# A change to a kernel

A Trainium2 kernel in raw Bass. Each change is traced through the code before it is run; then its result is given, and at the end why.

## The kernel

This version passes the check below. Lines that stand in the diff are not repeated here, as marked.

~~~python
import concourse.bass as bass
import numpy as np
from concourse import mybir
from contextlib import ExitStack
P = 128
BATCH = 2048
TILES = BATCH // P
D = 128
TABLES = 26
SLOTS = TABLES + 1
PAD = 32
NG = SLOTS - 1
HALF = SLOTS // 2
PAIRS = SLOTS * (SLOTS - 1) // 2
# ... lines 15 to 40 stand in the diff
def folded_pairs():
    out = []
    for e in range(HALF, HALF + PAIRS):
        r, c = e // NG, e % NG
        if c >= HALF - r:
            out.append((HALF - r, c + 1))
        else:
            out.append((HALF + r, HALF + 1 + r + c))
    return out
def build(nc, table, rows_in, hot_ids, hot_tables, bottom_t, w1, b1, w2, row_vecs, out):
# ... lines 51 to 61 stand in the diff
        def ps(name, shape, dt=fp32):
            return ctx.enter_context(nc.psum_tensor(name, shape, dt))
# ... lines 64 to 80 stand in the diff
        fill_mask = sb("fill_mask", [P, HALF - 1, HALF - 1])
        ZT = [sb(f"ZT{s}", [P, len(CHUNKS), 2, P]) for s in range(2)]
        w1_sb = sb("w1_sb", [P, len(CHUNKS) + 1, N1])
        w2_sb = sb("w2_sb", [P, C1, N2])
        b1_sb = sb("b1_sb", [P, C1])
        vec_sb = sb("vec_sb", [P, 2, N2])
# ... lines 87 to 106 stand in the diff
        mask_ones = sem("mask_ones")
        mask_ready = sem("mask_ready")
        rows_counted = sem("rows_counted")
        rows_wide = sem("rows_wide")
        pads_zero = sem("pads_zero")
        part0 = sem("part0")
        part1 = sem("part1")
        rest = sem("rest")
# ... lines 115 to 122 stand in the diff
        z_ready = sem("z_ready")
        folded_high = sem("folded_high")
        folded_all = sem("folded_all")
        zt_full = sem("zt_full")
        zt_moved = sem("zt_moved")
        h1_full = sem("h1_full")
        h1_moved = sem("h1_moved")
        h2_full = sem("h2_full")
        h2_moved = sem("h2_moved")
        prod_done = sem("prod_done")
        y_out = sem("y_out")
        block = ctx.enter_context(nc.Block())
# ... lines 135 to 175 stand in the diff
        @block.gpsimd
        def _(pool):
            pool.memset(ident[:], 0.0).then_inc(ident_zero, 1)
            pool.wait_ge(ident_zero, 1)
            pool.affine_select(out=ident[:], in_=ident[:], compare_op=ALU.not_equal, fill=1.0, base=0,
                               pattern=[[-1, P]], channel_multiplier=1).then_inc(ident_ready, 1)
            pool.iota(row_number[:], pattern=[[ROWS, HC_MAX]], base=0, channel_multiplier=1
                      ).then_inc(rows_counted, 1)
            pool.memset(fill_mask[:], 1.0).then_inc(mask_ones, 1)
            pool.wait_ge(mask_ones, 1)
            pool.affine_select(out=fill_mask[:], in_=fill_mask[:], compare_op=ALU.is_ge, fill=0.0,
# ... lines 187 to 346 stand in the diff
                dve.wait_ge(folded_high, t + 1)
                first = PAD * (HALF - 1) + HALF + 1 + PAD + 1
                low = Z[:].rearrange("p g f -> p (g f)")[:, first:first + (PAD + 1) * (HALF - 1)]
                dve.copy_predicated(folded[:, 1:HALF, 0:HALF - 1], fill_mask[:].bitcast(i32),
# ... lines 351 to 510 stand in the diff
    from concourse import mybir as _mybir
    from concourse.bass_utils import run_bass_kernel_spmd as _run
    tables = [_np.asarray(inputs[f"tbl_{f}"]) for f in range(TABLES)]
    hot, rest = pick([t.shape[0] for t in tables])
    ids = _np.asarray(inputs["ids"])
# ... lines 516 to 534 stand in the diff
        "b1": _np.asarray(inputs["b_top1"]).reshape(C1, P).T,
# ... lines 536 to 542 stand in the diff
        a = _np.ascontiguousarray(a)
        arrays[f"in_{name}_dram"] = a
        dram[name] = nc.dram_tensor(f"in_{name}_dram", a.shape, _mybir.dt.from_np(a.dtype), kind="ExternalInput").ap()
    out = nc.dram_tensor("out_0_dram", (P, TILES), _mybir.dt.float32, kind="ExternalOutput").ap()
    build(nc, dram["table"], dram["rows"], dram["hot_ids"], [dram[f"hot{u}"] for u in range(HOT)],
          dram["bottom_t"], dram["w1"], dram["b1"], dram["w2"], dram["vecs"], out)
    r = _run(nc, [arrays], core_ids=[0])
    return _np.asarray(r.results[0]["out_0_dram"]).reshape(BATCH, 1)
~~~

## The check

Each version is built for the chip and then run in the instruction-level simulator with its race detector on. The run must end, and the outputs must be finite and agree with the reference within bounds. A version can fail by a data race, a semaphore race, a deadlock, NaN or inf, wrong values, a read of memory that it has not written, or a refusal by the build. The simulator fills memory that was never written with NaN and refuses most reads of bytes that still belong to an earlier tile. The race detector takes semaphore waits and drains, with what follows from them, as order. Queue order serves between TensorE's matmuls and transposes, except in the row-tile case below; on another engine it does not order a compute instruction's write after an earlier compute instruction's read, whatever the distance. It also counts as data races, when nothing orders them, two engines on one PSUM bank and 32-partition quadrant, reads included; two matmuls from different row tiles of one tiling mode into one bank and quadrant; and two Pool instructions in which different Q7 cores both read or both write the same 16 partitions, the cores being counted from each operand's start partition. A wait on an engine's compute instruction covers its earlier compute instructions. Most reads of SBUF or PSUM bytes last written under another tensor's name are refused, padding included.

## Change 1, to the kernel above

~~~diff
--- before.py
+++ after.py
@@ -15,26 +15,41 @@
 N1, N2 = 512, 256
 C1 = N1 // P
 PARTS = 3
-HOT = 6
-GATHERED = TABLES - HOT
+ALWAYS = 16
+SOMETIMES = 4
+HOT = TABLES - ALWAYS
+HOT_BASE = HOT - SOMETIMES
 FOUR = 4
-UNITS = GATHERED // FOUR
 BLOCKS = P // PAD
-BOTTOM_SLOT = GATHERED
-HOT_SLOT = GATHERED + 1
+TILE_COLUMNS = BLOCKS * (1 + ALWAYS // FOUR)
+BOTTOM_SLOT = ALWAYS + SOMETIMES
 ROWS = 125
-RING = 10
-QUAD = 4
-WIDE = QUAD * P
-HALF_WIDE = WIDE // 2
-STAGES = 3
+RING = 7
+XTILES = 4
+WIDE = 2 * P
+STAGES = 4
+PIECES = 4
 GROUPS_PER_BANK = 16
 CHUNKS = [min(P, PAIRS - P * c) for c in range(-(-PAIRS // P))]
+GROUPS = TILES // 2
+HOTS = [HOT_BASE, HOT, HOT, HOT_BASE, HOT, HOT, HOT_BASE, HOT]
+FIRST = [sum(HOTS[:n]) for n in range(GROUPS + 1)]
+LOOKUPS = [(n, u) for n in range(GROUPS) for u in range(HOTS[n])]
+UNITS = []
+for _t in range(TILES):
+    if HOTS[_t // 2] == HOT_BASE:
+        UNITS.append((_t, None))
+    UNITS += [(_t, _j) for _j in range(BLOCKS)]
+UNITS_OF = {b: [n for n, (t, j) in enumerate(UNITS) if BLOCKS * t + (j or 0) == b] for b in range(TILES * BLOCKS)}
+JOBS = [(2 * m, 2 * m + 1) for m in range(GROUPS - 1)] + [(TILES - 2,), (TILES - 1,)]
+JOB_OF = {t: (g, tiles.index(t)) for g, tiles in enumerate(JOBS) for t in tiles}
+def hot_slot(u):
+    return BOTTOM_SLOT + 1 + u if u < HOT_BASE else ALWAYS + u - HOT_BASE
 def pick(rows):
     order = sorted(range(TABLES), key=lambda f: (rows[f], f))
-    return sorted(order[:HOT], key=lambda f: (rows[f], f)), sorted(order[HOT:])
+    return order[:HOT], sorted(order[HOT:])
 def features(hot, gathered):
-    return [1 + f for f in gathered] + [0] + [1 + f for f in hot]
+    return [1 + f for f in gathered + hot[HOT_BASE:]] + [0] + [1 + f for f in hot[:HOT_BASE]]
 def pair_row(a, b):
     f, g = min(a, b), max(a, b)
     return f * SLOTS - f * (f + 1) // 2 + g - f - 1
@@ -51,11 +66,12 @@
     fp32, bf16, i16, i32 = mybir.dt.float32, mybir.dt.bfloat16, mybir.dt.int16, mybir.dt.int32
     ALU = mybir.AluOpType
     ACT = mybir.ActivationFunctionType
-    HC = [t.shape[0] // ROWS for t in hot_tables]
+    HC = [t.shape[1] // D for t in hot_tables]
     HC_MAX = max(HC)
-    assert all(ROWS * c == t.shape[0] for c, t in zip(HC, hot_tables))
-    QUADS = TILES // QUAD
-    COLUMNS = TILES * UNITS * BLOCKS
+    PIECE = [(0, c // 2, c) for c in HC]
+    PIECE_MAX = max(max(b - a, c - b) for a, b, c in PIECE)
+    PRODUCTS = [[PARTS * sum(HC[:u]) for u in range(h + 1)] for h in HOTS]
+    SLICES = PIECES * BLOCKS * 2
     with ExitStack() as ctx:
         def sb(name, shape, dt=fp32):
             return ctx.enter_context(nc.sbuf_tensor(name, shape, dt))
@@ -64,17 +80,16 @@
         def sem(name):
             return ctx.enter_context(nc.semaphore(name))
         ident = sb("ident", [P, P])
-        rows_sb = sb("rows_sb", [P, COLUMNS + UNITS * BLOCKS], i32)
-        idx = rows_sb[:, 0:COLUMNS]
+        rows_sb = sb("rows_sb", [P, (TILES + 1) * TILE_COLUMNS], i32)
+        idx = rows_sb[:, 0:TILES * TILE_COLUMNS]
         X = sb("X", [P, RING, BLOCKS, D])
-        XT = [sb(f"XT{s}", [P, P, PAD]) for s in range(2)]
-        ids_wide = [sb(f"ids_wide{s}", [ROWS, HOT, WIDE], i16) for s in range(2)]
+        XT = sb("XT", [P, XTILES, P, SLOTS])
+        ids_wide = sb("ids_wide", [ROWS, HOT, WIDE], i16)
         row_number = sb("row_number", [P, HC_MAX], i16)
-        row_wide = sb("row_wide", [P, HC_MAX, HALF_WIDE], i16)
-        stage = [sb(f"stage{s}", [ROWS, HC_MAX * D]) for s in range(STAGES)]
+        row_wide = sb("row_wide", [P, HC_MAX, WIDE], i16)
+        stage = [sb(f"stage{s}", [ROWS, PIECE_MAX * D]) for s in range(STAGES)]
         tab = [sb(f"tab{u}", [ROWS, PARTS, HC[u] * D], bf16) for u in range(HOT)]
         onehot = [sb(f"onehot{s}", [ROWS, HC_MAX, WIDE], bf16) for s in range(2)]
-        hotT = [sb(f"hotT{s}", [P, HOT, WIDE]) for s in range(2)]
         bottomT = sb("bottomT", [P, TILES, P])
         Z = sb("Z", [P, NG, PAD])
         folded = sb("folded", [P, HALF + 1, NG])
@@ -87,20 +102,21 @@
         h1T = sb("h1T", [P, C1, 2 * P])
         h2 = sb("h2", [P, N2])
         y = sb("y", [P, TILES])
-        xt_ps = [ps(f"xt_ps{b}", [P, P, FOUR]) for b in range(2)]
+        xt_ps = [ps(f"xt_ps{b}", [P, 512]) for b in range(2)]
         gram_ps = ps("gram_ps", [P, 2, 512])
-        hot_ps = ps("hot_ps", [P, WIDE])
-        zt_ps = ps("zt_ps", [P, 512])
-        h1_ps = ps("h1_ps", [P, 2, 2 * P])
-        h2_ps = ps("h2_ps", [P, 512])
+        hot_ps = [ps(f"hot_ps{b}", [P, 512]) for b in range(2)]
+        zh_ps = ps("zh_ps", [P, 512])
+        h1_ps = ps("h1_ps", [P, 512])
         rows_loaded = sem("rows_loaded")
         idx_ready = sem("idx_ready")
         gathered = [sem(f"gathered{g}") for g in range(RING)]
-        hot_ids_in = [sem(f"hot_ids_in{s}") for s in range(2)]
+        ids_low_in = sem("ids_low_in")
+        ids_high_in = sem("ids_high_in")
         stage_in = [sem(f"stage_in{s}") for s in range(STAGES)]
         bottom_in = sem("bottom_in")
         w1_in = sem("w1_in")
         w2_in = sem("w2_in")
+        b1_in = sem("b1_in")
         vecs_in = sem("vecs_in")
         ident_zero = sem("ident_zero")
         ident_ready = sem("ident_ready")
@@ -115,8 +131,8 @@
         part2 = sem("part2")
         onehot_ready = sem("onehot_ready")
         hot_full = sem("hot_full")
-        hot_moved = sem("hot_moved")
-        placed = sem("placed")
+        hot_placed = sem("hot_placed")
+        bottom_placed = sem("bottom_placed")
         xt_full = sem("xt_full")
         xt_moved = [sem(f"xt_moved{b}") for b in range(2)]
         gram_full = sem("gram_full")
@@ -135,41 +151,59 @@
         def wait(eng, s, value):
             if value > 0:
                 eng.wait_ge(s, value)
-        def moved_before(b, n):
-            return (n + 1 - b) // 2
-        def lookups_ended(t):
-            n, tt = t // QUAD + 1, t % QUAD
-            if n == QUADS:
-                return {}
-            return {at: HOT * n + u for at, u in ((1, 0), (3, 1)) if tt == 0} | {
-                at: HOT * n + u for at, u in ((1, 2),) if tt == 1} | {
-                at: HOT * n + u for at, u in ((0, 3), (2, 4)) if tt == 2} | {
-                at: HOT * n + u for at, u in ((1, 5),) if tt == 3}
+        def zt_bank(t):
+            return zh_ps if t < TILES - 1 else xt_ps[0]
+        def h1_bank(g, c):
+            if g < len(JOBS) - 1:
+                return h1_ps[:, 2 * P * (c % 2):2 * P * (c % 2) + P * len(JOBS[g])]
+            return (h1_ps, xt_ps[1], hot_ps[0], hot_ps[1])[c][:, 0:P]
+        def ended(b):
+            n = b // (2 * BLOCKS) + 1
+            if n == GROUPS:
+                return []
+            per_block = PIECES * (b % (2 * BLOCKS))
+            low = PRODUCTS[n][-1] * per_block // SLICES
+            high = PRODUCTS[n][-1] * (per_block + PIECES) // SLICES
+            return [FIRST[n] + u for u in range(HOTS[n]) if low < PRODUCTS[n][u + 1] <= high]
         @block.sync
         def _(sp):
-            def load_hot_ids(n):
-                wait(sp, onehot_ready, 2 * HOT * (n - 1))
-                sp.dma_start(ids_wide[n % 2][:], hot_ids[n:n + 1, :, :].to_broadcast([ROWS, HOT, WIDE])
-                             ).then_inc(hot_ids_in[n % 2], 16)
-            def load_table(u):
-                wait(sp, part2, u - STAGES + 1)
-                sp.dma_start(stage[u % STAGES][:, 0:HC[u] * D].rearrange("p (c d) -> p c d", d=D),
-                             hot_tables[u].rearrange("(c p) d -> p c d", p=ROWS)).then_inc(stage_in[u % STAGES], 16)
+            LOW = HOT // 2
+            def load_low_ids(n):
+                if n > 0:
+                    sp.wait_ge(onehot_ready, FIRST[n - 1] + LOW)
+                sp.dma_start(ids_wide[:, 0:LOW, :], hot_ids[n:n + 1, 0:LOW, :].to_broadcast([ROWS, LOW, WIDE])
+                             ).then_inc(ids_low_in, 16)
+            def load_high_ids(n):
+                wait(sp, onehot_ready, FIRST[n])
+                sp.dma_start(ids_wide[:, LOW:HOTS[n], :],
+                             hot_ids[n:n + 1, LOW:HOTS[n], :].to_broadcast([ROWS, HOTS[n] - LOW, WIDE])
+                             ).then_inc(ids_high_in, 16)
+            def load_piece(q):
+                u, h = q // 2, q % 2
+                begin, end = PIECE[u][h], PIECE[u][h + 1]
+                wait(sp, part2, q - STAGES + 1)
+                sp.dma_start(stage[q % STAGES][:, 0:D * (end - begin)], hot_tables[u][:, D * begin:D * end]
+                             ).then_inc(stage_in[q % STAGES], 16)
             sp.dma_start(rows_sb[:], rows_in).then_inc(rows_loaded, 16)
-            load_table(0)
-            load_hot_ids(0)
-            load_table(1)
-            load_table(2)
+            load_piece(0)
+            load_low_ids(0)
+            for q in range(1, STAGES):
+                load_piece(q)
+            load_high_ids(0)
+            for q in range(STAGES, 2 * HOT_BASE):
+                load_piece(q)
+            sp.dma_start(b1_sb[:], b1).then_inc(b1_in, 16)
             sp.dma_start(bottomT[:], bottom_t).then_inc(bottom_in, 16)
-            load_table(3)
-            load_table(4)
-            load_table(5)
+            load_low_ids(1)
+            for q in range(2 * HOT_BASE, 2 * HOT):
+                load_piece(q)
+            load_high_ids(1)
             sp.dma_start(w1_sb[:], w1).then_inc(w1_in, 16)
             sp.dma_start(w2_sb[:], w2).then_inc(w2_in, 16)
-            sp.dma_start(b1_sb[:], b1).then_inc(vecs_in, 16)
             sp.dma_start(vec_sb[:], row_vecs.to_broadcast([P, 2, N2])).then_inc(vecs_in, 16)
-            for n in range(1, QUADS):
-                load_hot_ids(n)
+            for n in range(2, GROUPS):
+                load_low_ids(n)
+                load_high_ids(n)
             sp.wait_ge(prod_done, TILES)
             sp.dma_start(out, y[:]).then_inc(y_out, 16)
             sp.wait_ge(y_out, 16)
@@ -187,160 +221,173 @@
                                base=HALF - 2, pattern=[[-1, HALF - 1], [-1, HALF - 1]], channel_multiplier=0
                                ).then_inc(mask_ready, 1)
             pool.wait_ge(idx_ready, 1)
-            for n in range(TILES * UNITS):
+            for n, (t, j) in enumerate(UNITS):
                 wait(pool, xt_full, n - RING + 1)
-                for j in range(BLOCKS):
-                    column = BLOCKS * n + j
-                    pool.indirect_dma_start(X[:, n % RING, j, :], None, table,
+                for k in range(FOUR):
+                    column = TILE_COLUMNS * t + (k if j is None else BLOCKS + FOUR * j + k)
+                    pool.indirect_dma_start(X[:, n % RING, k, :], None, table,
                                             bass.IndirectOffsetOnAxis(idx[:, column:column + 1], 0)
                                             ).then_inc(gathered[n % RING], 16)
         @block.tensor
         def _(pe):
-            def transposes(t, k):
-                n = UNITS * t + k
-                if t == TILES:
-                    return
-                pe.wait_ge(gathered[n % RING], 16 * BLOCKS * (n // RING + 1))
-                wait(pe, xt_moved[n % 2], moved_before(n % 2, n))
-                for j in range(BLOCKS):
-                    mm = pe.transpose(xt_ps[n % 2][:, PAD * j:PAD * (j + 1), :].rearrange("d s f -> d (s f)"),
-                                      X[:, n % RING, j, :], ident[:])
+            def transposes(n):
+                pe.wait_ge(gathered[n % RING], 16 * FOUR * (n // RING + 1))
+                wait(pe, xt_moved[n % 2], n // 2)
+                for k in range(FOUR):
+                    mm = pe.transpose(xt_ps[n % 2][:, P * k:P * (k + 1)], X[:, n % RING, k, :], ident[:])
                 mm.then_inc(xt_full, 1)
-            def gram(t, j):
-                if j == 0:
-                    pe.wait_ge(xt_moved[0], moved_before(0, UNITS * (t + 1)))
-                    pe.wait_ge(xt_moved[1], moved_before(1, UNITS * (t + 1)))
-                    pe.wait_ge(placed, 2 * (t + 1))
-                    wait(pe, z_ready, t)
-                for pos in range(PAD * j, PAD * (j + 1)):
+            def gram(b, piece):
+                t, j = b // BLOCKS, b % BLOCKS
+                if piece == 0:
+                    for n in UNITS_OF[b]:
+                        pe.wait_ge(xt_moved[n % 2], n // 2 + 1)
+                    if j == 0:
+                        pe.wait_ge(hot_placed, FIRST[t // 2 + 1])
+                        pe.wait_ge(bottom_placed, t + 1)
+                        wait(pe, z_ready, t)
+                count = PAD // PIECES
+                for pos in range(PAD * j + count * piece, PAD * j + count * (piece + 1)):
                     group, q = pos // 4, pos % 4
                     at = NG * (group % GROUPS_PER_BANK)
-                    mm = pe.matmul(gram_ps[PAD * q:PAD * (q + 1), group // GROUPS_PER_BANK, at:at + NG],
-                                   XT[t % 2][:, pos, :], XT[t % 2][:, pos, 1:SLOTS], start=True, stop=True)
-                mm.then_inc(gram_full, 1)
-            def half_lookup(half):
-                i = half // 2
-                u = i % HOT
-                first = half % 2 == 0
-                if first:
-                    pe.wait_ge(onehot_ready, 2 * (i + 1))
-                    wait(pe, hot_moved, i)
-                chunks = range(HC[u] // 2) if first else range(HC[u] // 2, HC[u])
-                for c in chunks:
-                    for part in range(PARTS):
-                        mm = pe.matmul(hot_ps[:], tab[u][:, part, D * c:D * (c + 1)], onehot[i % 2][:, c, :],
-                                       start=(c == 0 and part == 0), stop=(c == HC[u] - 1 and part == PARTS - 1))
-                if not first:
-                    mm.then_inc(hot_full, 1)
+                    mm = pe.matmul(gram_ps[PAD * q:PAD * q + SLOTS, group // GROUPS_PER_BANK, at:at + NG],
+                                   XT[:, t % XTILES, pos, :], XT[:, t % XTILES, pos, 1:SLOTS], start=True, stop=True)
+                if piece == PIECES - 1:
+                    mm.then_inc(gram_full, 1)
+            def lookups(n, begin, end):
+                for at in range(begin, end):
+                    u = sum(1 for p in PRODUCTS[n][1:] if p <= at)
+                    i = FIRST[n] + u
+                    c, part = (at - PRODUCTS[n][u]) // PARTS, (at - PRODUCTS[n][u]) % PARTS
+                    if at == PRODUCTS[n][u]:
+                        if n < 2:
+                            pe.wait_ge(part0, 2 * (u + 1))
+                            pe.wait_ge(part1, 2 * (u + 1))
+                            pe.wait_ge(part2, 2 * (u + 1))
+                        pe.wait_ge(onehot_ready, i + 1)
+                        wait(pe, hot_placed, i - 1)
+                    mm = pe.matmul(hot_ps[i % 2][:, 0:WIDE], tab[u][:, part, D * c:D * (c + 1)], onehot[i % 2][:, c, :],
+                                   start=(c == 0 and part == 0), stop=(c == HC[u] - 1 and part == PARTS - 1))
+                    if at + 1 == PRODUCTS[n][u + 1]:
+                        mm.then_inc(hot_full, 1)
+            def lookup_slice(b, s):
+                n = b // (2 * BLOCKS) + 1
+                if n < GROUPS:
+                    k = PIECES * (b % (2 * BLOCKS)) + s
+                    lookups(n, PRODUCTS[n][-1] * k // SLICES, PRODUCTS[n][-1] * (k + 1) // SLICES)
             def z_transposes(t):
                 pe.wait_ge(folded_all, t + 1)
-                wait(pe, zt_moved, t)
+                if t < TILES - 1:
+                    wait(pe, zt_moved, t)
+                    wait(pe, h2_moved, t - 1 if t % 2 == 1 else t - 2)
+                else:
+                    pe.wait_ge(xt_moved[0], (len(UNITS) + 1) // 2)
                 pairs = folded[:].rearrange("p r c -> p (r c)")[:, HALF:HALF + PAIRS]
                 for c, k in enumerate(CHUNKS):
-                    mm = pe.transpose(zt_ps[0:k, P * c:P * (c + 1)], pairs[:, P * c:P * c + k], ident[:])
+                    mm = pe.transpose(zt_bank(t)[0:k, P * c:P * (c + 1)], pairs[:, P * c:P * c + k], ident[:])
                 mm.then_inc(zt_full, 1)
-            def layer1(m, c):
+            def layer1(g, c):
+                tiles = JOBS[g]
+                count = len(tiles)
                 if c == 0:
-                    pe.wait_ge(w1_in, 16)
-                    pe.wait_ge(zt_moved, 2 * m + 2)
-                if c % 2 == 0:
-                    wait(pe, h1_moved, C1 * m + c)
-                pe.matmul(h1_ps[:, c % 2, :], w1_sb[:, len(CHUNKS), P * c:P * (c + 1)],
-                          bottomT[:, 2 * m:2 * m + 2, :], start=True, stop=False)
+                    if g == 0:
+                        pe.wait_ge(w1_in, 16)
+                    pe.wait_ge(zt_moved, tiles[-1] + 1)
+                if g == len(JOBS) - 1:
+                    pe.wait_ge(h1_moved, C1 * g)
+                    pe.wait_ge(xt_moved[1], len(UNITS) // 2)
+                    pe.wait_ge(hot_placed, len(LOOKUPS))
+                elif c % 2 == 0:
+                    wait(pe, h1_moved, C1 * g + c)
+                pe.matmul(h1_bank(g, c), w1_sb[:, len(CHUNKS), P * c:P * (c + 1)],
+                          bottomT[:, tiles[0]:tiles[0] + count, :], start=True, stop=False)
                 for j, k in enumerate(CHUNKS):
-                    mm = pe.matmul(h1_ps[:, c % 2, :], w1_sb[0:k, j, P * c:P * (c + 1)], ZT[m % 2][0:k, j, :, :],
-                                   start=False, stop=(j == len(CHUNKS) - 1))
+                    mm = pe.matmul(h1_bank(g, c), w1_sb[0:k, j, P * c:P * (c + 1)],
+                                   ZT[g % 2][0:k, j, 0:count, :], start=False, stop=(j == len(CHUNKS) - 1))
                 mm.then_inc(h1_full, 1)
             def layer2(t):
+                g = JOB_OF[t][0]
                 if t == 0:
                     pe.wait_ge(w2_in, 16)
-                pe.wait_ge(h1_moved, C1 * (t // 2 + 1))
                 wait(pe, h2_moved, t)
+                pe.wait_ge(zt_moved, min(2 * (t // 2) + 3, TILES - 1))
                 for c in range(C1):
-                    mm = pe.matmul(h2_ps[:, 0:N2], h1T[:, c, P * (t % 2):P * (t % 2 + 1)], w2_sb[:, c, :],
+                    pe.wait_ge(h1_moved, C1 * g + c + 1)
+                    mm = pe.matmul(zh_ps[:, 0:N2], h1T[:, c, P * (t % 2):P * (t % 2 + 1)], w2_sb[:, c, :],
                                    start=(c == 0), stop=(c == C1 - 1))
                 mm.then_inc(h2_full, 1)
-            def step(t):
-                n, tt = t // QUAD + 1, t % QUAD
-                begin, count = ((0, 4), (4, 3), (7, 3), (10, 2))[tt]
-                def lookups(at):
-                    if n < QUADS and at < count:
-                        half_lookup(2 * HOT * n + begin + at)
-                def mlp(at):
-                    m = t // 2 - 1
-                    if m < 0:
-                        return
-                    if t % 2 == 0:
-                        layer1(m, at)
-                    elif at == 0:
-                        layer1(m, 3)
-                    else:
-                        layer2(2 * m + at - 1)
-                transposes(t + 1, 0)
-                gram(t, 0)
-                lookups(0)
-                if t > 0:
+            def mlp(t, j):
+                g = t // 2 - 1
+                if j == 1 and t > 0:
                     z_transposes(t - 1)
-                gram(t, 1)
-                transposes(t + 1, 1)
-                mlp(0)
-                gram(t, 2)
-                transposes(t + 1, 2)
-                lookups(1)
-                gram(t, 3)
-                transposes(t + 1, 3)
-                mlp(1)
-                lookups(2)
-                mlp(2)
-                lookups(3)
-                transposes(t + 1, 4)
+                if t == TILES - 1 and j >= 2:
+                    layer1(len(JOBS) - 2, 2 * (j - 2))
+                    layer1(len(JOBS) - 2, 2 * (j - 2) + 1)
+                if g >= 0:
+                    if t % 2 == 0 and j >= 2:
+                        layer1(g, j - 2)
+                    if t % 2 == 1 and j < 2:
+                        layer1(g, j + 2)
+                    if t % 2 == 1 and j >= 2:
+                        layer2(2 * g + j - 2)
+            def step(b):
+                for n in UNITS_OF.get(b + 1, []):
+                    transposes(n)
+                for s in range(PIECES):
+                    lookup_slice(b, s)
+                    gram(b, s)
+                mlp(b // BLOCKS, b % BLOCKS)
             pe.wait_ge(ident_ready, 1)
-            pe.wait_ge(pads_zero, 3)
-            for u in range(HOT):
-                pe.wait_ge(part0, u + 1)
-                pe.wait_ge(part1, u + 1)
-                pe.wait_ge(part2, u + 1)
-                half_lookup(2 * u)
-                half_lookup(2 * u + 1)
-                if u < UNITS:
-                    transposes(0, u)
+            pe.wait_ge(pads_zero, 2)
+            for u in range(HOT_BASE):
+                lookups(0, PRODUCTS[0][u], PRODUCTS[0][u + 1])
+                if u == 3:
+                    for n in UNITS_OF[0]:
+                        transposes(n)
             pe.wait_ge(bottom_in, 16)
-            for t in range(TILES):
-                step(t)
+            for b in range(TILES * BLOCKS):
+                step(b)
             z_transposes(TILES - 1)
+            layer2(TILES - 2)
             for c in range(C1):
-                layer1(TILES // 2 - 1, c)
-            layer2(TILES - 2)
+                layer1(len(JOBS) - 1, c)
             layer2(TILES - 1)
-        def move_xt(eng, copy, t, k):
-            n = UNITS * t + k
+        def move_xt(eng, copy, n):
+            t, j = UNITS[n]
             b = n % 2
             eng.wait_ge(xt_full, n + 1)
-            wait(eng, gram_full, BLOCKS * (t - 1))
-            copy(XT[t % 2][:, :, FOUR * k:FOUR * (k + 1)], xt_ps[b][:]).then_inc(xt_moved[b], 1)
+            if j is None:
+                wait(eng, gram_full, BLOCKS * (t - XTILES + 1))
+                copy(XT[:, t % XTILES, :, ALWAYS:ALWAYS + SOMETIMES],
+                     xt_ps[b][:].rearrange("d (s f) -> d s f", f=FOUR)).then_inc(xt_moved[b], 1)
+            else:
+                wait(eng, gram_full, BLOCKS * (t - XTILES) + j + 1)
+                copy(XT[:, t % XTILES, PAD * j:PAD * (j + 1), 0:ALWAYS].rearrange("d s (k f) -> d s k f", f=FOUR),
+                     xt_ps[b][:].rearrange("d (k s f) -> d s k f", s=PAD, f=FOUR)).then_inc(xt_moved[b], 1)
         @block.vector
         def _(dve):
-            def move(t, k):
-                if t < TILES and (UNITS * t + k) % 2 == 1:
-                    move_xt(dve, nc.vector.tensor_copy, t, k)
+            def moves(b):
+                for n in UNITS_OF.get(b, []):
+                    if n % 2 == 1:
+                        move_xt(dve, nc.vector.tensor_copy, n)
             def one_hot(i):
-                n, u = i // HOT, i % HOT
-                if n == QUADS:
+                if i >= len(LOOKUPS):
                     return
+                n, u = LOOKUPS[i]
                 if u == 0:
-                    dve.wait_ge(hot_ids_in[n % 2], 16 * (n // 2 + 1))
+                    dve.wait_ge(ids_low_in, 16 * (n + 1))
+                if u == HOT // 2:
+                    dve.wait_ge(ids_high_in, 16 * (n + 1))
                 wait(dve, hot_full, i - 1)
-                for h in range(2):
-                    part = slice(HALF_WIDE * h, HALF_WIDE * (h + 1))
-                    dve.tensor_tensor(onehot[i % 2][:, 0:HC[u], part],
-                                      ids_wide[n % 2][:, u:u + 1, part].to_broadcast([ROWS, HC[u], HALF_WIDE]),
-                                      row_wide[0:ROWS, 0:HC[u], :], ALU.is_equal).then_inc(onehot_ready, 1)
-            def z_blocks(t):
+                dve.tensor_tensor(onehot[i % 2][:, 0:HC[u], :],
+                                  ids_wide[:, u:u + 1, :].to_broadcast([ROWS, HC[u], WIDE]),
+                                  row_wide[0:ROWS, 0:HC[u], :], ALU.is_equal).then_inc(onehot_ready, 1)
+            def z_transpose(t):
                 dve.wait_ge(gram_full, BLOCKS * (t + 1))
                 wait(dve, folded_all, t)
                 dve.transpose(Z[:].rearrange("p g (b m) -> p g b m", b=2),
                               gram_ps[:, :, 0:NG * GROUPS_PER_BANK].rearrange("p b (m g) -> p g b m", g=NG)
                               ).then_inc(z_ready, 1)
+            def fold(t):
                 dve.wait_ge(z_ready, t + 1)
                 wait(dve, zt_full, t)
                 dve.tensor_copy(folded[:], Z[:, :, HALF::-1].rearrange("p g f -> p f g")).then_inc(folded_high, 1)
@@ -351,160 +398,162 @@
                                     low.rearrange("p (r c) -> p r c", c=PAD + 1)[:, :, 0:HALF - 1]
                                     ).then_inc(folded_all, 1)
             def move_zt(t):
-                m = t // 2
+                g, at = JOB_OF[t]
                 dve.wait_ge(zt_full, t + 1)
-                wait(dve, h1_full, C1 * (m - 1))
-                dve.tensor_copy(ZT[m % 2][:, :, t % 2, :],
-                                zt_ps[:, 0:len(CHUNKS) * P].rearrange("p (c s) -> p c s", s=P)).then_inc(zt_moved, 1)
+                wait(dve, h1_full, C1 * (g - 1))
+                dve.tensor_copy(ZT[g % 2][:, :, at, :],
+                                zt_bank(t)[:, 0:len(CHUNKS) * P].rearrange("p (c s) -> p c s", s=P)).then_inc(zt_moved, 1)
             def layer3(t):
+                if t == 0:
+                    dve.wait_ge(vecs_in, 16)
                 dve.wait_ge(h2_full, t + 1)
                 wait(dve, prod_done, t)
-                dve.tensor_tensor(h2[:], h2_ps[:, 0:N2], vec_sb[:, 0, :], ALU.add).then_inc(h2_moved, 1)
+                dve.tensor_tensor(h2[:], zh_ps[:, 0:N2], vec_sb[:, 0, :], ALU.add).then_inc(h2_moved, 1)
                 dve.wait_ge(h2_moved, t + 1)
                 dve.scalar_tensor_tensor(h2[:], h2[:], 0.0, vec_sb[:, 1, :], ALU.max, ALU.mult,
                                          accum_out=y[:, t:t + 1]).then_inc(prod_done, 1)
-            def after_lookup(t, at):
-                ended = lookups_ended(t)
-                if at in ended:
-                    one_hot(ended[at] + 2)
-            def split_rest(u):
-                dve.wait_ge(part0, u + 1)
-                dve.tensor_tensor(stage[u % STAGES][:, 0:HC[u] * D], stage[u % STAGES][:, 0:HC[u] * D],
-                                  tab[u][:, 0, :], ALU.subtract).then_inc(rest, 1)
-            def split_last(u):
-                dve.wait_ge(part1, u + 1)
-                dve.tensor_tensor(tab[u][:, 2, :], stage[u % STAGES][:, 0:HC[u] * D], tab[u][:, 1, :],
+            def split_rest(q):
+                u, h = q // 2, q % 2
+                at = slice(D * PIECE[u][h], D * PIECE[u][h + 1])
+                part = stage[q % STAGES][:, 0:at.stop - at.start]
+                dve.wait_ge(part0, q + 1)
+                dve.tensor_tensor(part, part, tab[u][:, 0, at], ALU.subtract).then_inc(rest, 1)
+            def split_last(q):
+                u, h = q // 2, q % 2
+                at = slice(D * PIECE[u][h], D * PIECE[u][h + 1])
+                dve.wait_ge(part1, q + 1)
+                dve.tensor_tensor(tab[u][:, 2, at], stage[q % STAGES][:, 0:at.stop - at.start], tab[u][:, 1, at],
                                   ALU.subtract).then_inc(part2, 1)
-            def step(t):
-                move(t + 1, 0)
-                after_lookup(t, 0)
-                if t > 0:
+            def step(b):
+                t, j = b // BLOCKS, b % BLOCKS
+                if j == 0 and t > 0:
+                    z_transpose(t - 1)
+                if j == 2 and t > 0:
                     move_zt(t - 1)
-                move(t + 1, 1)
-                move(t + 1, 2)
-                after_lookup(t, 1)
-                z_blocks(t)
-                move(t + 1, 3)
-                if t % 2 == 1 and t > 1:
+                moves(b + 1)
+                for i in ended(b):
+                    one_hot(i + 2)
+                if j == 0 and t > 0:
+                    fold(t - 1)
+                if b < SOMETIMES:
+                    u = HOT_BASE + b
+                    split_rest(2 * u)
+                    split_rest(2 * u + 1)
+                    split_last(2 * u)
+                    split_last(2 * u + 1)
+                if t >= 3 and t % 2 == 1 and j == 3:
                     layer3(t - 3)
-                after_lookup(t, 2)
-                if t % 2 == 1 and t > 1:
-                    layer3(t - 2)
-                after_lookup(t, 3)
-                move(t + 1, 4)
+                if t >= 4 and t % 2 == 0 and j == 0:
+                    layer3(t - 3)
             dve.wait_ge(rows_loaded, 16)
             chunks = idx.rearrange("p (t c) -> p t c", t=TILES)
-            starts = rows_sb[:, COLUMNS:].rearrange("p (t c) -> p t c", t=1)
-            dve.tensor_tensor(chunks, chunks, starts.to_broadcast([P, TILES, UNITS * BLOCKS]), ALU.add
+            starts = rows_sb[:, TILES * TILE_COLUMNS:].rearrange("p (t c) -> p t c", t=1)
+            dve.tensor_tensor(chunks, chunks, starts.to_broadcast([P, TILES, TILE_COLUMNS]), ALU.add
                               ).then_inc(idx_ready, 1)
-            for s in range(2):
-                dve.memset(XT[s][:, :, SLOTS:PAD], 0.0).then_inc(pads_zero, 1)
-            dve.memset(zt_ps[:], 0.0).then_inc(pads_zero, 1)
+            dve.memset(gram_ps[:], 0.0).then_inc(pads_zero, 1)
+            dve.memset(zh_ps[:], 0.0).then_inc(pads_zero, 1)
             dve.wait_ge(rows_counted, 1)
             dve.tensor_copy(row_wide[:], row_number[:].rearrange("p (c o) -> p c o", o=1
-                                                                 ).to_broadcast([P, HC_MAX, HALF_WIDE])
+                                                                 ).to_broadcast([P, HC_MAX, WIDE])
                             ).then_inc(rows_wide, 1)
             dve.wait_ge(rows_wide, 1)
             split_rest(0)
-            split_rest(1)
             one_hot(0)
-            split_last(0)
-            one_hot(1)
-            split_rest(2)
-            split_last(1)
-            split_last(2)
-            for u in range(3, HOT):
-                split_rest(u)
-                split_last(u)
-                if u == 3:
-                    move(0, 1)
-                one_hot(u - 1)
+            for q in range(2 * HOT_BASE):
+                if q + 1 < 2 * HOT_BASE:
+                    split_rest(q + 1)
+                split_last(q)
+                if q % 2 == 1:
+                    one_hot(q // 2 + 1)
             dve.wait_ge(mask_ready, 1)
-            dve.wait_ge(vecs_in, 32)
-            move(0, 3)
-            one_hot(HOT - 1)
-            one_hot(HOT)
-            one_hot(HOT + 1)
-            for t in range(TILES):
-                step(t)
+            moves(0)
+            one_hot(HOT_BASE + 1)
+            for b in range(TILES * BLOCKS):
+                step(b)
+            z_transpose(TILES - 1)
+            fold(TILES - 1)
+            layer3(TILES - 3)
             move_zt(TILES - 1)
             layer3(TILES - 2)
             layer3(TILES - 1)
         @block.scalar
         def _(act):
-            def move(t, k):
-                if t < TILES and (UNITS * t + k) % 2 == 0:
-                    move_xt(act, nc.scalar.copy, t, k)
-            def keep_hot(i):
-                n, u = i // HOT, i % HOT
+            def moves(b):
+                for n in UNITS_OF.get(b, []):
+                    if n % 2 == 0:
+                        move_xt(act, nc.scalar.copy, n)
+            def place_hot(i):
+                n, u = LOOKUPS[i]
+                at = 2 * n % XTILES
                 act.wait_ge(hot_full, i + 1)
-                wait(act, placed, 2 * QUAD * (n - 1))
-                act.copy(hotT[n % 2][:, u, :], hot_ps[:]).then_inc(hot_moved, 1)
-            def place(t):
+                wait(act, gram_full, 2 * BLOCKS * (n - 1))
+                act.copy(XT[:, at:at + 2, :, hot_slot(u)], hot_ps[i % 2][:, 0:WIDE].rearrange("d (t s) -> d t s", t=2)
+                         ).then_inc(hot_placed, 1)
+            def place_bottom(t):
                 if t == TILES:
                     return
-                wait(act, gram_full, BLOCKS * (t - 1))
-                act.copy(XT[t % 2][:, :, BOTTOM_SLOT].rearrange("d (g q) -> d g q", q=4),
-                         bottomT[:, t, :].rearrange("d (q g) -> d g q", q=4)).then_inc(placed, 1)
-                act.wait_ge(hot_moved, HOT * (t // QUAD + 1))
-                act.copy(XT[t % 2][:, :, HOT_SLOT:SLOTS],
-                         hotT[t // QUAD % 2][:, :, P * (t % QUAD):P * (t % QUAD + 1)].rearrange("d u s -> d s u")
-                         ).then_inc(placed, 1)
-            def relu_h1(m, c_from):
-                act.wait_ge(h1_full, C1 * m + c_from + 2)
-                wait(act, h2_full, 2 * m)
-                for c in range(c_from, c_from + 2):
-                    act.activation(h1T[:, c, :], h1_ps[:, c % 2, :], ACT.Relu,
-                                   bias=b1_sb[:, c:c + 1]).then_inc(h1_moved, 1)
-            def after_lookup(t, at):
-                ended = lookups_ended(t)
-                if at in ended:
-                    keep_hot(ended[at])
-            def split_first(u):
-                act.wait_ge(stage_in[u % STAGES], 16 * (u // STAGES + 1))
-                act.copy(tab[u][:, 0, :], stage[u % STAGES][:, 0:HC[u] * D]).then_inc(part0, 1)
-            def split_second(u):
-                act.wait_ge(rest, u + 1)
-                act.copy(tab[u][:, 1, :], stage[u % STAGES][:, 0:HC[u] * D]).then_inc(part1, 1)
-            def step(t):
-                move(t + 1, 0)
-                after_lookup(t, 0)
-                move(t + 1, 1)
-                if t % 2 == 1 and t > 1:
-                    relu_h1(t // 2 - 1, 2)
-                move(t + 1, 2)
-                after_lookup(t, 1)
-                move(t + 1, 3)
-                if t % 2 == 0 and t > 0:
-                    relu_h1(t // 2 - 1, 0)
-                after_lookup(t, 2)
-                place(t + 1)
-                after_lookup(t, 3)
-                move(t + 1, 4)
+                wait(act, gram_full, BLOCKS * (t - XTILES + 1))
+                act.copy(XT[:, t % XTILES, :, BOTTOM_SLOT].rearrange("d (g q) -> d g q", q=4),
+                         bottomT[:, t, :].rearrange("d (q g) -> d g q", q=4)).then_inc(bottom_placed, 1)
+            def relu(g, c):
+                tiles = JOBS[g]
+                act.wait_ge(h1_full, C1 * g + (c + 1 if g == len(JOBS) - 1 else c - c % 2 + 2))
+                if c == 0:
+                    wait(act, h2_full, tiles[0] if len(tiles) == 2 else tiles[0] - 1)
+                at = P * (tiles[0] % 2)
+                act.activation(h1T[:, c, at:at + P * len(tiles)], h1_bank(g, c), ACT.Relu,
+                               bias=b1_sb[:, c:c + 1]).then_inc(h1_moved, 1)
+            def split_first(q):
+                u, h = q // 2, q % 2
+                at = slice(D * PIECE[u][h], D * PIECE[u][h + 1])
+                act.wait_ge(stage_in[q % STAGES], 16 * (q // STAGES + 1))
+                act.copy(tab[u][:, 0, at], stage[q % STAGES][:, 0:at.stop - at.start]).then_inc(part0, 1)
+            def split_second(q):
+                u, h = q // 2, q % 2
+                at = slice(D * PIECE[u][h], D * PIECE[u][h + 1])
+                act.wait_ge(rest, q + 1)
+                act.copy(tab[u][:, 1, at], stage[q % STAGES][:, 0:at.stop - at.start]).then_inc(part1, 1)
+            def relus(t, j):
+                g = t // 2 - 1
+                if g >= 0 and t % 2 == 1 and j == 0:
+                    relu(g, 0)
+                    relu(g, 1)
+                if g >= 0 and t % 2 == 1 and j == 2:
+                    relu(g, 2)
+                    relu(g, 3)
+            def step(b):
+                t, j = b // BLOCKS, b % BLOCKS
+                relus(t, j)
+                moves(b + 1)
+                for i in ended(b):
+                    place_hot(i)
+                if j == 2:
+                    place_bottom(t + 1)
+                if b < SOMETIMES:
+                    u = HOT_BASE + b
+                    split_first(2 * u)
+                    split_first(2 * u + 1)
+                    split_second(2 * u)
+                    split_second(2 * u + 1)
+                if t == TILES - 1 and j >= 2:
+                    relu(len(JOBS) - 2, 2 * (j - 2))
+                    relu(len(JOBS) - 2, 2 * (j - 2) + 1)
             split_first(0)
-            split_first(1)
-            split_second(0)
-            split_first(2)
-            split_second(1)
-            split_second(2)
-            for u in range(3, HOT):
-                split_first(u)
-                split_second(u)
-                keep_hot(u - 3)
-                if u == 3:
-                    move(0, 0)
-            keep_hot(3)
-            move(0, 2)
-            keep_hot(4)
-            move(0, 4)
-            keep_hot(5)
+            for q in range(2 * HOT_BASE):
+                if q + 1 < 2 * HOT_BASE:
+                    split_first(q + 1)
+                split_second(q)
+                if q % 2 == 1 and q > 2:
+                    place_hot(q // 2 - 1)
+            moves(0)
+            place_hot(HOT_BASE - 1)
             act.wait_ge(bottom_in, 16)
-            act.wait_ge(vecs_in, 32)
-            place(0)
-            for t in range(TILES):
-                step(t)
-            relu_h1(TILES // 2 - 1, 0)
-            relu_h1(TILES // 2 - 1, 2)
+            act.wait_ge(b1_in, 16)
+            place_bottom(0)
+            for b in range(TILES * BLOCKS):
+                step(b)
+            for c in range(C1):
+                relu(len(JOBS) - 1, c)
 def kernel(**inputs):
     import numpy as _np
     import concourse.bacc as _bacc
@@ -516,19 +565,23 @@
     pos = _np.arange(P)
     lane = PAD * (pos % 4) + pos // 4
     sample = lane[None, :] * TILES + _np.arange(TILES)[:, None]
-    starts = _np.cumsum([0] + [tables[f].shape[0] for f in rest])[:-1].astype(_np.int32)
-    placed = ids[sample][:, :, rest].reshape(TILES, BLOCKS, PAD, UNITS, FOUR)
-    placed = placed.transpose(2, 4, 0, 3, 1).reshape(P, TILES * UNITS * BLOCKS)
-    starts = _np.broadcast_to(starts.reshape(1, UNITS, FOUR, 1).transpose(0, 2, 1, 3), (PAD, FOUR, UNITS, BLOCKS))
-    starts = starts.reshape(P, UNITS * BLOCKS)
-    hot_ids = ids[sample][:, :, hot].reshape(TILES // QUAD, WIDE, HOT).transpose(0, 2, 1).astype(_np.int16)
+    listed = rest + hot[HOT_BASE:]
+    starts = _np.cumsum([0] + [tables[f].shape[0] for f in listed])[:-1].astype(_np.int32)
+    wanted = ids[sample][:, :, listed].reshape(TILES, BLOCKS, PAD, TILE_COLUMNS // BLOCKS, FOUR)
+    always = wanted[:, :, :, :-1].transpose(2, 4, 0, 1, 3).reshape(P, TILES, ALWAYS)
+    extra = wanted[:, :, :, -1].transpose(2, 3, 0, 1).reshape(P, TILES, BLOCKS)
+    columns = _np.concatenate([extra, always], axis=2).reshape(P, TILES * TILE_COLUMNS)
+    lists = starts.reshape(TILE_COLUMNS // BLOCKS, FOUR).T
+    lists = _np.concatenate([_np.repeat(lists[:, -1:], BLOCKS, axis=1), _np.tile(lists[:, :-1], (1, BLOCKS))], axis=1)
+    starts = _np.tile(lists, (PAD, 1))
+    hot_ids = ids[sample][:, :, hot].reshape(GROUPS, WIDE, HOT).transpose(0, 2, 1).astype(_np.int16)
     feature = features(hot, rest)
     pairs = [pair_row(feature[a], feature[b]) for a, b in folded_pairs()]
     order = pairs + [0] * (P * len(CHUNKS) - PAIRS) + [PAIRS + d for d in range(D)]
     w1 = _np.asarray(inputs["W_top1"])[order].reshape(len(CHUNKS) + 1, P, N1).transpose(1, 0, 2)
     host = {
-        "table": _np.concatenate([tables[f] for f in rest], axis=0),
-        "rows": _np.concatenate([placed, starts], axis=1),
+        "table": _np.concatenate([tables[f] for f in listed], axis=0),
+        "rows": _np.concatenate([columns, starts], axis=1),
         "hot_ids": hot_ids,
         "bottom_t": _np.asarray(inputs["r_bottom_output"]).reshape(P, TILES, D).transpose(2, 1, 0),
         "w1": w1,
@@ -536,7 +589,8 @@
         "w2": _np.asarray(inputs["W_top2"]).reshape(C1, P, N2).transpose(1, 0, 2),
         "vecs": _np.stack([_np.asarray(inputs["b_top2"]), _np.asarray(inputs["W_top3"])[:, 0]])[None],
     }
-    host |= {f"hot{u}": tables[f] for u, f in enumerate(hot)}
+    host |= {f"hot{u}": tables[f].reshape(-1, ROWS, D).transpose(1, 0, 2).reshape(ROWS, -1)
+             for u, f in enumerate(hot)}
     nc = _bacc.Bacc("TRN2", target_bir_lowering=False, num_devices=1)
     arrays, dram = {}, {}
     for name, a in host.items():
~~~

### Trace

1. Hunks in order.
   - Constants: HOT=10, HOT_BASE=6, RING=7, XTILES=4, STAGES=4, `UNITS`, `JOBS`, `hot_slot`.
   - `HC`, `PIECE` and `PRODUCTS` come from the table shapes.
   - SBUF: one `XT` [P,4,P,27], one `ids_wide`, `stage` cut into pieces, `hotT` gone.
   - PSUM: `xt_ps` 2, `gram_ps` 2, `hot_ps` 2, `zh_ps` 1, `h1_ps` 1.
   - Semaphores: `ids_low_in`, `ids_high_in`, `b1_in`, `hot_placed`, `bottom_placed`.
   - All engine programs rewritten: SP loads, Pool gathers, PE, DVE, ACT.
   - Host packing of ids, starts and hot tables.

2. Space. PSUM is 2+2+2+1+1 = 8 banks, exactly full. SBUF without the HC terms: XT 55296, X 14336, bottomT and w1 8192 each, ZT 6144, ids 5120, w2 and h1T 4096 each, Z 3328, vec 2048, folded 1456, rows 1360, h2 1024, mask 676, ident 512, about 116 KB. The rest is about 2560·HC_MAX + 768·sum(HC). With HC of 8 throughout this is 82 KB, under the usable 208 KiB. The table shapes are not printed, so the total cannot be formed.

3. Are gram rows 27..31 of each quadrant read unwritten? The matmul writes `gram_ps[PAD * q:PAD * q + SLOTS, ...]`, while `dve.transpose` reads all 128 partitions. `dve.memset(gram_ps[:], 0.0)` writes them under that name, and PE waits `pads_zero, 2`. The Trainium skill's PSUM page says partitions that a matmul does not cover keep their data, and each gram matmul has start=True, so set bits add nothing stale. Chunk 2 of `zh_ps` has k=95; its rows 95..127 at columns 256:384 are memset, and `layer2` touches only columns 0:256. Closed.

4. XT reuse. A block unit of tile t waits `gram_full` ≥ 4(t-4)+j+1, so block j of the previous owner is read. For t=4, j=0 that is 1. Extra units and the bottom slot wait 4(t-3), all of tile t-4. `place_hot` for group n writes tiles 2n and 2n+1 after 8(n-1), so tiles through 2n-3 are finished. Slots: gathered 0..15, extras or hot 6..9 in 16..19, bottom 20, hot 0..5 in 21..26. All 27 are filled for both kinds of group. `gram` waits for the units of its block and, at j=0, for `FIRST[t//2+1]` placements and `bottom_placed` t+1. Every later piece and block follows on the PE queue.

5. Units. Groups 0, 3 and 6 have six tables, hence six extra units and 70 in all, 35 per parity. Even units go to ACT and odd to DVE, each on its own bank. `transposes(n)` waits `n // 2` moves, so n-2 has left the bank. Gathers reuse ring slot n%7 after `xt_full` n-6, and PE expects 64·(n//7+1). The final waits (70+1)//2 = 35 and 70//2 = 35 match.

6. Does `zh_ps` collide between its two uses? At T=3: z_transposes(2) at j=1, layer2(0) at j=2, layer2(1) at j=3. layer2(0) waits `zt_moved` ≥ 3. z_transposes(3) at T=4 waits `h2_moved` ≥ 2, and z_transposes(4) also 2, with exactly two layer2 calls issued so far. At T=15, z_transposes(14) waits h2_moved 12, and layer2(12) waits zt_moved min(15,15)=15. z_transposes(15) goes to `xt_ps[0]` after all 35 even moves. Reads and writes of the bank are separated throughout.

7. h1 banks. c=0 and c=1 fill both halves of `h1_ps`; `relu` waits until both are full (c - c%2 + 2), so ACT never reads beside PE. c=2 waits `h1_moved` 4g+2. Job 7 is tile 14: layer1(7,0) waits h1_moved 28, supplied by relu(6,3) at the start of ACT's (15,2). relu(7,0) waits h2_full 13, i.e. layer2(12), issued at PE's (15,2) after layer1(7,1). It overwrites the left half while layer2(13) reads the right half. Job 8 writes the right half after h2_full 14. Its four banks wait for h1_moved 32, 35 odd moves and `hot_placed` 68. ZT[0] for tile 15 is rewritten after h1_full 28, the last reader being job 6.

8. DVE tail. layer3(12) comes at (15,3), then z_transpose(15), fold(15), layer3(13), move_zt(15), layer3(14), layer3(15). PE does z_transposes(15), then layer2(14), which needs h2_moved 14 from layer3(13). That precedes move_zt(15) and needs only layer2(13). No cycle.

9. Lookups. Lookup i waits `onehot_ready` i+1 and `hot_placed` i-1, so bank i%2 has been read. one_hot(i) waits hot_full i-1, freeing its buffer. The prologue makes one_hot 0..7 and places 0..5; `ended(b)` uses the same floor bounds as the four slices, so each i from 6 is placed once and one_hot(i+2) follows. If lookups 6, 7, 8 all end in one block, one_hot(8) follows 6's end on DVE, and `moves(b + 1)` before it needs only transposes that PE issues first in the step.

10. Id and table loads. Low ids n wait FIRST[n-1]+5, high ids FIRST[n]; each half is free by then. SP issues high ids(1) behind piece 19, which waits part2 ≥ 16. Does one_hot(11), which waits `ids_high_in` 32, come before DVE's splits at b=1? It is called when lookup 9 ends. That would need the first four of ten tables to hold at most a quarter of the products. With equal sizes they hold 40% and end in block 3, after part2 reaches 16 in block 1. Strongly uneven sizes would deadlock; the sizes are not printed. Lookup u=6 likewise waits for splits made at b=0.

11. Stage pieces. load_piece(q) waits part2 q-3, the last reader of its slot. split_last waits part1, whose ACT producer waited `rest`, so DVE's in-place subtraction is ordered too. part0, part1 and part2 ≥ 2(u+1) cover both halves of a table before its first product. Lookups of groups 2 and up inherit this.

12. Values. Partition s·4+f gathers feature 4k+f of block sample s. The transposed columns (k s f) map to slot 4k+f, and the extra columns (s f) run with k as block. Host axes (2,4,0,1,3) and (2,3,0,1) agree, as do the starts tiled by f. `features` lists rest, hot[6:], 0, hot[:6], matching `hot_slot`. Table row c·125+p equals the iota. The views have at most three free dims.

13. Ranking: no certain fault. The riskiest new accesses are the shared `zh_ps` bank, closed by `pe.wait_ge(zt_moved, min(2 * (t // 2) + 3, TILES - 1))` with the h2_moved wait, and the SP order of step 10, safe unless the hot tables are very uneven. The forecast is a pass, with deadlock or space as the remaining risk.

Verdict before the run: it passes the check (chance of passing: 82 in 100).

### Result

The version passed the check. It also gave the right result on a Trainium2 chip.

## Why change 1 passed

A near version failed with a data race:

~~~text
PsumBankConflict: PSUM bank conflict (core 0): Activation READ(hot_ps) and the earlier PE WRITE(hot_ps) both use PSUM bank 4, partitions 0-31, and nothing orders them: the earlier instruction is PE instruction #43 and engine Activation is only synchronized with PE instructions through #24.
Prior Instruction I-1096 :  PE Matmult out=[dt.float32@hot_ps_set+256:[[512, 128], [1, 256]]] in=[dt.bfloat16@onehot1_set+1536:[[2560, 125], [1, 256]], dt.bfloat16@tab1_set+768:[[3072, 125], [1, 128]]] start_tensor_calc=False stop_tensor_calc=False tile_size=(128, 128) tile_position=(0, 0) 
[cut]
~~~

From that version to this one (the hunks that bear on the fault; 15 others are left out):

~~~diff
--- before.py
+++ after.py
@@ -105,8 +105,7 @@
         xt_ps = [ps(f"xt_ps{b}", [P, 512]) for b in range(2)]
         gram_ps = ps("gram_ps", [P, 2, 512])
-        hot_ps = ps("hot_ps", [P, 2, WIDE])
-        zt_ps = ps("zt_ps", [P, 512])
-        h1_ps = ps("h1_ps", [P, 2, 2 * P])
-        h2_ps = ps("h2_ps", [P, 512])
+        hot_ps = [ps(f"hot_ps{b}", [P, 512]) for b in range(2)]
+        zh_ps = ps("zh_ps", [P, 512])
+        h1_ps = ps("h1_ps", [P, 512])
         rows_loaded = sem("rows_loaded")
         idx_ready = sem("idx_ready")
@@ -260,5 +266,5 @@
                         pe.wait_ge(onehot_ready, i + 1)
                         wait(pe, hot_placed, i - 1)
-                    mm = pe.matmul(hot_ps[:, i % 2, :], tab[u][:, part, D * c:D * (c + 1)], onehot[i % 2][:, c, :],
+                    mm = pe.matmul(hot_ps[i % 2][:, 0:WIDE], tab[u][:, part, D * c:D * (c + 1)], onehot[i % 2][:, c, :],
                                    start=(c == 0 and part == 0), stop=(c == HC[u] - 1 and part == PARTS - 1))
                     if at + 1 == PRODUCTS[n][u + 1]:
@@ -471,5 +488,5 @@
                 act.wait_ge(hot_full, i + 1)
                 wait(act, gram_full, 2 * BLOCKS * (n - 1))
-                act.copy(XT[:, at:at + 2, :, hot_slot(u)], hot_ps[:, i % 2, :].rearrange("d (t s) -> d t s", t=2)
+                act.copy(XT[:, at:at + 2, :, hot_slot(u)], hot_ps[i % 2][:, 0:WIDE].rearrange("d (t s) -> d t s", t=2)
                          ).then_inc(hot_placed, 1)
             def place_bottom(t):
~~~

The place most easily broken is the alternating hot lookup output. While ACT's `place_hot(i)` reads one result, PE already writes lookup i+1, because `wait(pe, hot_placed, i - 1)` asks only for lookups up to i-2. That overlap is legal only if the two results are in different banks: `hot_ps = [ps(f"hot_ps{b}", [P, 512]) for b in range(2)]`, with `hot_ps[i % 2][:, 0:WIDE]` on both sides.

The near version had `hot_ps = ps("hot_ps", [P, 2, WIDE])`: 2·256·4 = 2048 bytes, one bank. Its message names a PE write at `hot_ps_set+256` using `onehot1` and `tab1`, which is lookup 1, against an ACT read, likely `place_hot(0)`. `tab1` offset 768 is chunk 6, part 0, the 19th product of lookup 1. With 24 products before it, that is #43, and #24 ends lookup 0. The columns were disjoint; the bank was not.

The deciding rule is in the check, the message and the PSUM skill page: two engines may not meet unordered in one bank and quadrant. The second hot bank fits in eight because `zt_ps` and `h2_ps` became `zh_ps`.

The trace in hindsight. The forecast was right. Step 9 decided it: "so bank i%2 has been read", with step 2's eight banks; step 13 ranked `zh_ps` as riskier.

Step 2 is false in one number: "mask 676". `fill_mask` is [P, 12, 12] fp32, 576 bytes; its sum of about 116 KB stands.

Steps 2 and 10 rested on unprinted table sizes. The pass settles space and build. The near message gives rows of 3072 for `tab1` and 2560 for `onehot1`, so HC[1]=8 and HC_MAX=10; #43 implies HC[0]=8. With `pick` sorting by rows, the first four tables hold at least 32 chunks and the other six at most 60, so the first four hold at least 32/92, about 35%, above the quarter that step 10's deadlock needs.

To carry over. When PSUM double buffering lets PE write one buffer while ACT reads the other, check that the two are separate 2 KiB banks, or separate quadrants, and not merely disjoint columns of one bank.
